# A change to a kernel

A Trainium2 kernel in raw Bass. Each change is traced through the code before it is run; then its result is given, and at the end why.

## The inputs

From the reference program:

~~~python
kernel_name = 'mk_prb_d1_jaxref_r8_8be2cf'
~~~

The reference program's inputs, by name, type and shape:

~~~text
L0_attn_x: float32 [16, 256, 128]
L0_attn_W_kv: float32 [128, 32]
L0_attn_g_kv: float32 [32]
L0_attn_W_kdec: float32 [32, 128]
L0_attn_W_vdec: float32 [32, 128]
L0_attn_W_q: float32 [128, 64]
L0_attn_W_qdec: float32 [64, 128]
L0_attn_W_krope: float32 [128, 512]
L0_attn_W_qrope: float32 [64, 512]
L0_attn_W_o: float32 [128, 128]
L0_ffn_Wg: float32 [128, 8]
L0_ffn_W1: float32 [8, 128, 512]
L0_ffn_b1: float32 [8, 512]
L0_ffn_W2: float32 [8, 512, 128]
L0_ffn_b2: float32 [8, 128]
L0_ffn_Ws1: float32 [128, 512]
L0_ffn_bs1: float32 [512]
L0_ffn_Ws2: float32 [512, 128]
L0_ffn_bs2: float32 [128]
~~~

## The kernel

This version passes the check below. Parts that the changes do not touch are left out, as marked.

~~~python
from contextlib import ExitStack
import concourse.bass as bass
from concourse import mybir
F32 = mybir.dt.float32
F32R = mybir.dt.float32r
BF16 = mybir.dt.bfloat16
ALU = mybir.AluOpType
ACT = mybir.ActivationFunctionType
AX = mybir.AxisListType
P = 128
B, T, C = 16, 256, 128
NT = T // P
TILES = B * NT
H, DC, DR = 16, 8, 32
D = DC + DR
HD = H * DC
RKV, RQ = 32, 64
E, F = 8, 512
FC = F // P
NE = E + 1
SCALE = float(D) ** -0.5
NEG = -1.0e30
KQ = 3 * D
KK = KQ + 2
GH = H // 2
GW = GH * DC
SMW = RKV + RQ + E
DIAG = P + DC
LN_EPS, RMS_EPS, TOP_EPS = 1e-5, 1e-6, 1e-9
SMALL_STEPS, ROT_STEPS = 13, 2 * (4 + 2)
INIT = 1 + NT * 2 + NT + 5
STEPS = H
SHIFT = 4
PV_LAG = 2
UNITS_AT = {
    1: (("t", 0, "q", 0), ("t", 0, "k", 0)), 2: (("t", 0, "q", 4), ("t", 0, "k", 4)),
    3: (("t", 0, "q", 8), ("t", 0, "k", 8)), 4: (("t", 0, "q", 12), ("t", 0, "k", 12)),
    5: (("t", 1, "q", 0), ("t", 1, "k", 0)), 6: (("s", 0), ("t", 1, "q", 4), ("s", 1), ("t", 1, "k", 4)),
    7: (("t", 1, "q", 8), ("s", 2), ("t", 1, "k", 8)), 8: (("t", 1, "q", 12), ("s", 3), ("t", 1, "k", 12), ("s", 4)),
    9: (), 10: (("s", 5), ("s", 6), ("s", 7)), 11: (("s", 8),), 12: (("s", 9), ("s", 10)),
    13: (("s", 11), ("s", 12)), 14: (("s", 13), ("s", 14)), 15: (("s", 15),)}
UNITS = [u for s in sorted(UNITS_AT) for u in UNITS_AT[s]]
MT_STEP = 1
PROJ_AT = {4: ("q", 0), 6: ("k", 0), 8: ("q", 1), 10: ("k", 1)}
ROT_AT = {s + 1: what for s, what in PROJ_AT.items()}
HIGH_AT = {s + 2: what for s, what in PROJ_AT.items()}
XT_STEP, SM_STEP, QK_STEP = 11, 12, 15
WO_STEP = SHIFT + PV_LAG + 2
B_UNITS = len(UNITS) + 1
B_FREES = len(UNITS) // 2
PROJ_UNITS = 4 * NT
def units_until(what):
    return UNITS.index(what) + 1
def by_dve(what):
    return what[0:3] == ("t", 0, "k")
def bank_of(what):
    return units_until(what) % 2
def uses_until(what, bank):
    return (units_until(what) + bank) // 2
def at_least(eng, sem, value):
    if isinstance(value, int) and value <= 0:
        return
    eng.wait_ge(sem, value)
def known(b, last=B - 1):
    return not isinstance(b, int) or 0 <= b <= last
class Chain:
    def __init__(self, eng, sem, b, per_batch):
        self.eng, self.sem, self.b, self.per, self.n = eng, sem, b, per_batch, 0
    def add(self, ins):
        self.n += 1
        ins.then_inc(self.sem, 1)
        return self.n
    def need(self, n=None):
        self.eng.wait_ge(self.sem, self.b * self.per + (self.n if n is None else n))
def build(nc, x, W_kv, g_kv, W_kdec, W_vdec, W_q, W_qdec, W_krope, W_qrope, W_o,
          Wg, W1, b1, W2, b2, Ws1, bs1, Ws2, bs2, rope, out):
    x_d = x.rearrange("b (j p) c -> p (b j) c", p=P)
    out_d = out.rearrange("b (j p) c -> p (b j) c", p=P)
    parts_d = nc.dram_tensor("xn_parts", (P, 2, B * T), F32R).ap()
    with ExitStack() as ctx:
        def sb(name, shape, dt):
            return ctx.enter_context(nc.sbuf_tensor(name, shape, dt))
        def sem(name):
            return ctx.enter_context(nc.semaphore(name))
        xres = sb("xres", [P, TILES, C], F32)
        lg = sb("lg", [P, TILES, E], F32)
        w2 = sb("w2", [P, NE, FC, C], F32)
        w1raw = sb("w1raw", [P, E, F], F32)
        bias1 = sb("bias1", [P, NE * FC], F32)
        b2x = sb("b2x", [NE, C], F32)
        wo = sb("wo", [HD, C], F32)
        wsm = sb("wsm", [P, 2 * P], F32R)
        wkr = sb("wkr", [P, 2, H * DR], F32R)
        wqa = sb("wqa", [2 * RQ, H, D], F32R)
        wqb = sb("wqb", [2 * RQ, H, D], F32R)
        wkv = sb("wkv", [3 * RKV, 2 * HD], F32R)
# ... lines 97 to 103 left out
        QK = sb("QK", [P, 2, 2, H, T], F32R)
        stk = {(s, j): sb(f"stk_{s}{j}", [P, H, KQ if s == "q" else KK], F32R)
               for s in "qk" for j in range(NT)}
        vpad = sb("vpad", [P, NT * H * P + P], F32)
        vraw = sb("vraw", [P, 2, NT, HD], F32)
        prob = sb("prob", [P, 4, 3 * P], F32)
        r = {s: sb(f"rot_{s}", [P, H, D], F32) for s in "qk"}
        t2 = sb("t2", [P, H, DR], F32)
        st6 = sb("st6", [P, NT, 6], F32)
# ... lines 113 to 157 left out
        banks = [ctx.enter_context(nc.psum_tensor(f"bank{i}", [P, 512], F32)) for i in range(8)]
        A_PS, B_PS, ST_PS, PV_PS = banks[0:2], banks[2:4], banks[4:6], banks[6:8]
        def diagonal(start):
            return vpad[:, start:start + GH * DIAG].rearrange("p (h c) -> p h c", c=DIAG)[:, :, 0:DC]
        def w1_part(e, part, start, n):
            return w1p[:, part, e * F + start:e * F + start + n] if e < E else ws1[:, part, start:start + n]
        N_X = 4
        XL = TILES // N_X
# ... lines 166 to 185 left out
        s_afill = sem("small_bank_filled")
        s_pfill = sem("projection_bank_filled")
        s_pfree = [sem(f"projection_bank{i}_free") for i in range(2)]
        s_bfill = sem("stack_bank_filled")
        s_bfree = [sem(f"stack_bank{i}_free") for i in range(2)]
        s_rot = {s: sem(f"rotated_{s}") for s in "qk"}
        s_kc = sem("key_content_ready")
        s_v = sem("values_ready")
        s_hi = {s: sem(f"high_{s}_stacked") for s in "qk"}
        s_dup = {s: sem(f"high_{s}_stacked_again") for s in "qk"}
        s_lo = {s: sem(f"low_{s}_stacked") for s in "qk"}
        s_nm = sem("negative_max_ready")
        s_mT = sem("max_rows_ready")
# ... lines 199 to 232 left out
        CHUNKS = TILES // 4
        WA_LOADS = 4 + 4 + 9 + 3
        WM_LOADS = 7
        def run_turns(eng, body):
            for b in (-3, -2, -1, 0, 1):
                body(b, b % 2)
            with eng.Fori(1, 6) as g:
                for par in range(2):
                    body(g * 2 + par, par)
            for b in (12, 13, 14, 15, 16):
                body(b, b % 2)
        def run_chunks(eng, body):
            body(0)
            with eng.Fori(1, CHUNKS // 2) as g:
                body(g)
        def stored_before(b, par):
            return 8 * (b - par)
        def scores_of(b, s):
            return (b, s - SHIFT) if s >= SHIFT else (b - 1, s - SHIFT + H)
        def values_of(b, s):
            return (b, s - SHIFT - PV_LAG) if s >= SHIFT + PV_LAG else (b - 1, s - SHIFT - PV_LAG + H)
        @block.sync
        def _(sp):
# ... lines 256 to 281 left out
            def turn(b, par):
                if known(b):
                    sp.wait_ge(s_mT, b + 1)
                    sp.dma_start(QK[KQ:KK, par, 0, :, :].bitcast(F32), mT[:, :].bitcast(F32)).then_inc(s_mrow, 16)
                if known(b + 3):
                    at = slice((b + 3) * T, (b + 4) * T) if isinstance(b, int) else bass.ds(sp.snap((b + 3) * T), T)
                    sp.wait_ge(s_xh, b + 4)
                    sp.wait_ge(s_xl, b + 4)
                    sp.wait_ge(s_x[0], 16)
                    sp.dma_start(parts_d[:, :, at].bitcast(F32), xhl[:, (par + 1) % 2, :, :].bitcast(F32)).then_inc(s_xst[(par + 1) % 2], 16)
# ... lines 292 to 297 left out
            def load_chunk(n, at):
                sp.dma_start(xc[n].bitcast(F32), parts_d[:, :, at].bitcast(F32)).then_inc(s_xc[n], 16)
            def store_chunk(g, n):
                m = (n + 1) * NE - 1
                at = slice((2 * g + n) * 4, (2 * g + n + 1) * 4) if isinstance(g, int) else \
                    bass.ds(sp.snap(g * 8 + 4 * n), 4)
                sp.wait_ge(s_comb[m % 2], g * NE + m // 2 + 1)
                sp.wait_ge(s_x[0], 16)
                sp.dma_start(out_d[:, at, :], xres[:, at, :]).then_inc(s_out, 16)
# ... lines 307 to 319 left out
        def _(pool):
# ... lines 321 to 346 left out
            def place(b, g, par):
                if g == 0:
                    pool.wait_ge(s_v, NT * (b + 1))
                at_least(pool, s_pv, (b - 1) * H + (g + 1) * GH)
                for j in range(NT):
                    nc.gpsimd.tensor_tensor(
                        diagonal((j * H + g * GH) * P),
                        vraw[:, par, j, g * GW:(g + 1) * GW].rearrange("p (h d) -> p h d", d=DC),
                        unit[:, 0:GH].unsqueeze(2).to_broadcast([P, GH, DC]), ALU.mult).then_inc(s_vp, 1)
            def stack(b, side, j):
                st = stk[side, j]
                again, low = (1, 2) if side == "q" else (2, 1)
                pool.wait_ge(s_hi[side], b * NT + j + 1)
                nc.gpsimd.tensor_tensor(st[:, :, low * D:(low + 1) * D], r[side][:, :, :], st[:, :, 0:D],
                                        ALU.subtract).then_inc(s_lo[side], 1)
                nc.gpsimd.tensor_tensor(st[:, :, again * D:(again + 1) * D], st[:, :, 0:D],
                                        unit[:, :].unsqueeze(2).to_broadcast([P, H, D]), ALU.mult).then_inc(s_dup[side], 1)
            def turn(b, par):
                for s in range(STEPS):
                    if known(b) and s == 0:
                        place(b, 0, par)
                    if known(b) and s == SHIFT + PV_LAG - 1:
                        place(b, 1, par)
                    if known(b + 2) and s in HIGH_AT:
                        stack(b + 2, *HIGH_AT[s])
                    if known(b + 3) and s == XT_STEP - 2:
                        pool.wait_ge(s_var, b + 4)
                        nc.gpsimd.tensor_tensor(rstd[:, :], rstd[:, :], mhalf[:, :], ALU.pow).then_inc(s_rstd, 1)
                    if known(b + 3) and s == SM_STEP + 1:
                        pool.wait_ge(s_ms, b + 4)
                        nc.gpsimd.tensor_tensor(rs[:, :], rs[:, :], mhalf[:, :], ALU.pow).then_inc(s_rs, 1)
            run_turns(pool, turn)
        @block.scalar
        def _(sc):
            act_f = nc.scalar.activation
            sc.wait_ge(s_const, 8)
            act_f(identr[:, :], ident[:, :], ACT.Copy).then_inc(s_cast, 1)
            act_f(identb[:, :], ident[:, :], ACT.Copy).then_inc(s_cast, 1)
            sc.wait_ge(s_biasT, 1)
            act_f(bias1[:, :], banks[1][:, 0:NE * FC], ACT.Copy).then_inc(s_bias, 1)
            def turn(b, par):
                for s in range(STEPS):
                    bb, h = scores_of(b, s)
                    if known(bb):
                        n = bb * H + h
                        sc.wait_ge(s_st, n + 1)
                        at_least(sc, s_pv, n - 3)
                        act_f(prob[:, h % 4, :], ST_PS[h % 2][:, 0:3 * P], ACT.Exp, scale=SCALE).then_inc(s_exp, 1)
                    bb, h = values_of(b, s)
                    if known(bb) and h % GH == GH - 1:
                        g = h // GH
                        rows = slice(g * GW, (g + 1) * GW)
                        sc.wait_ge(s_pv, bb * H + h + 1)
                        at_least(sc, s_oT, bb)
                        act_f(num[rows], PV_PS[g][0:GW, 0:T], ACT.Copy).then_inc(s_ev, 1)
                        act_f(den[rows], PV_PS[g][GW:2 * GW, 0:T], ACT.Copy).then_inc(s_ev, 1)
                    if s == MT_STEP and known(b):
                        sc.wait_ge(s_bfill, (b + 1) * B_UNITS)
                        at_least(sc, s_mrow, 16 * b)
                        act_f(mT[:, :], B_PS[0][0:2 * H, 0:T], ACT.Copy).then_inc(s_mT, 1)
                    if known(b + 1):
                        for what in UNITS_AT.get(s, ()):
                            if what[0] == "s" or by_dve(what):
                                continue
                            _, j, side, h0 = what
                            rows = KK if side == "k" else KQ
                            bank = bank_of(what)
                            sc.wait_ge(s_bfill, (b + 1) * B_UNITS + units_until(what))
                            at_least(sc, s_st, (b - 1) * H + h0 + 4)
                            act_f(QK[0:rows, (par + 1) % 2, "qk".index(side), h0:h0 + 4, j * P:(j + 1) * P],
                                  B_PS[bank][0:rows, :].rearrange("p (h t) -> p h t", h=4),
                                  ACT.Copy).then_inc(s_bfree[bank], 1)
                    if known(b + 2) and s in PROJ_AT:
                        side, j = PROJ_AT[s]
                        n = (b + 2) * NT + j
                        if side == "k":
                            sc.wait_ge(s_pfill, (b + 2) * PROJ_UNITS + 4 * j + 3)
                            at_least(sc, s_vp, 2 * NT * (b + 1))
                            act_f(vraw[:, par, j, :], banks[0][:, HD:2 * HD], ACT.Copy).then_inc(s_v, 1)
                            at_least(sc, s_lo["k"], n)
                            act_f(r["k"][:, :, 0:DC], banks[0][:, 0:HD].rearrange("p (h d) -> p h d", h=H),
                                  ACT.Copy).then_inc(s_pfree[0], 1)
                    if known(b + 2) and s in HIGH_AT:
                        side, j = HIGH_AT[s]
                        n = (b + 2) * NT + j
                        if side == "k":
                            sc.wait_ge(s_pfree[0], (b + 2) * 4 + 2 * j + 2)
                        sc.wait_ge(s_rot[side], n + 1)
                        at_least(sc, s_bfill, (b + 1) * B_UNITS + units_until(("t", j, side, H - 4)) if known(b + 1) else 0)
                        act_f(stk[side, j][:, :, 0:D], r[side][:, :, :], ACT.Copy).then_inc(s_hi[side], 1)
                    if known(b + 3) and s == XT_STEP:
                        sc.wait_ge(s_afill, (b + 3) * 3 + 1)
                        at_least(sc, s_xst[(par + 1) % 2], stored_before(b + 3, (par + 1) % 2))
                        at_least(sc, s_pfill, (b + 2) * PROJ_UNITS)
                        act_f(xhl[:, (par + 1) % 2, 0, :], banks[0][:, 0:T], ACT.Copy).then_inc(s_xh, 1)
                    if known(b + 3) and s == SM_STEP:
                        sc.wait_ge(s_afill, (b + 3) * 3 + 2)
                        at_least(sc, s_small, b + 3)
                        act_f(smt[:, :, :], banks[1][:, :].rearrange("p (j c) -> p j c", j=NT)[:, :, 0:SMW],
                              ACT.Copy).then_inc(s_smh, 1)
                    if known(b + 3) and s == QK_STEP:
                        sc.wait_ge(s_afill, (b + 3) * 3 + 3)
                        at_least(sc, s_pfill, (b + 3) * PROJ_UNITS)
                        act_f(qsT[:, :, :], banks[0][:, 0:T].rearrange("p (j t) -> p j t", j=NT),
                              ACT.Copy).then_inc(s_smT, 1)
                        act_f(ksT[:, :, :], banks[0][0:3 * RKV, T:2 * T].rearrange("p (j t) -> p j t", j=NT),
                              ACT.Copy).then_inc(s_smT, 1)
                    if isinstance(b, int) and b == B - 1:
                        if s == 2:
                            sc.wait_ge(s_rt, 1)
                            act_f(pr, pr, ACT.Exp).then_inc(s_exr, 1)
                        if 5 <= s < 5 + E:
                            e = s - 5
                            if e == 0:
                                sc.wait_ge(s_wm, 16 * WM_LOADS)
                                sc.wait_ge(s_st, (B - 1) * H)
                            act_f(w1_part(e, 0, 0, F), w1raw[:, e, :], ACT.Copy).then_inc(s_w1h, 1)
            run_turns(sc, turn)
            sc.wait_ge(s_ws, 16)
            act_f(w1_part(E, 0, 0, F), ws1raw, ACT.Copy).then_inc(s_w1h, 1)
            def chunks(g):
                for n in range(2):
                    sc.wait_ge(s_cwt, g * 2 + n + 1)
                    act_f(cwT[:, :], banks[7][0:NE, :], ACT.Copy).then_inc(s_cwe, 1)
                    for e in range(NE):
                        m = n * NE + e
                        for c in range(FC):
                            k = e * FC + c
# ... lines 475 to 481 left out
        def _(dve):
            V = nc.vector
# ... lines 484 to 505 left out
            def normalise(b, steps):
                i = b * NT
                at_least(dve, c_a, b * SMALL_STEPS)
                at_least(dve, s_xn, b * NT)
                for n in range(N_X):
                    if not isinstance(b, int) or n == i // XL:
                        dve.wait_ge(s_x[n], 16)
                for j in range(NT):
                    at = slice(i + j, i + j + 1) if isinstance(b, int) else bass.ds(i + j, 1)
                    steps.add(V.bn_stats(st6[:, j, :], xres[:, at, :]))
                steps.need()
                steps.add(V.memset(pace[:, :], 0.0))
                for j in range(NT):
                    steps.add(V.bn_aggr(mv[:, j, :], st6[:, j, :]))
                steps.need()
                V.tensor_scalar(rstd[:, :], mv[:, :, 1], LN_EPS, None, ALU.add).then_inc(s_var, 1)
            def normalised(b):
                i = b * NT
                dve.wait_ge(s_rstd, b + 1)
                at_least(dve, s_afill, 3 * b - 2)
                for j in range(NT):
                    at = slice(i + j, i + j + 1) if isinstance(b, int) else bass.ds(i + j, 1)
                    V.tensor_scalar(xn[:, j:j + 1, :], xres[:, at, :], mv[:, j, 0:1], rstd[:, j:j + 1],
                                    ALU.subtract, ALU.mult).then_inc(s_xn, 1)
            def small_products(b, steps):
                low = banks[1][:, :].rearrange("p (j c) -> p j c", j=NT)
                dve.wait_ge(s_smh, b + 1)
                at = slice(b * NT, (b + 1) * NT) if isinstance(b, int) else bass.ds(b * NT, NT)
                steps.add(V.tensor_tensor(lg[:, at, :], low[:, :, P + RKV + RQ:P + SMW], smt[:, :, RKV + RQ:SMW], ALU.add))
                steps.add(V.tensor_tensor(smt[:, :, 0:RKV + RQ], low[:, :, P:P + RKV + RQ],
                                          smt[:, :, 0:RKV + RQ], ALU.add))
                steps.need()
                kv, qc = smt[:, :, 0:RKV], smt[:, :, RKV:RKV + RQ]
                steps.add(V.tensor_tensor(sq[:, :, :], kv, kv, ALU.mult))
                at_least(dve, s_afill, 3 * b)
                steps.add(V.tensor_copy(qs[:, :, 0, :], qc))
                steps.need()
                steps.add(V.tensor_reduce(ss[:, :], sq[:, :, :], AX.X, ALU.add))
                steps.need()
                V.tensor_scalar(rs[:, :], ss[:, :], 1.0 / RKV, RMS_EPS, ALU.mult, ALU.add).then_inc(s_ms, 1)
            def small_stacks(b, steps):
                kv, qc = smt[:, :, 0:RKV], smt[:, :, RKV:RKV + RQ]
                dve.wait_ge(s_rs, b + 1)
                steps.add(V.tensor_tensor(kv, kv, rs[:, :].unsqueeze(2).to_broadcast([P, NT, RKV]), ALU.mult))
                steps.need()
                steps.add(V.tensor_copy(ks[:, :, 0:3:2, :], kv.unsqueeze(2).to_broadcast([P, NT, 2, RKV])))
                steps.need()
                steps.add(V.tensor_tensor(ks[:, :, 1, :], kv, ks[:, :, 0, :], ALU.subtract))
                V.tensor_tensor(qs[:, :, 1, :], qc, qs[:, :, 0, :], ALU.subtract).then_inc(s_small, 1)
            def rotate(b, side, j, steps):
                n = b * NT + j
                out = r[side]
                at_least(dve, s_hi[side], n)
                at_least(dve, s_lo[side], n)
                at_least(dve, s_rot["k" if side == "q" else "q"], n if side == "q" else n + 1)
                if side == "q":
                    for half in range(2):
                        hs = slice(half * GH, (half + 1) * GH)
                        bank = 1 - half
                        dve.wait_ge(s_pfill, b * PROJ_UNITS + 4 * j + half + 1)
                        ps = banks[bank][:, 0:GH * D].rearrange("p (h d) -> p h d", h=GH)
                        steps.add(V.tensor_tensor(out[:, hs, :], ps,
                                                  cosx[:, j, :].unsqueeze(1).to_broadcast([P, GH, D]), ALU.mult))
                        turned(ps[:, :, DC:D], hs, j, steps, bank)
                else:
                    dve.wait_ge(s_pfill, b * PROJ_UNITS + 4 * j + 4)
                    ps = banks[1][:, :].rearrange("p (h d) -> p h d", h=H)
                    steps.add(V.tensor_tensor(out[:, :, DC:D], ps,
                                              cosx[:, j, DC:D].unsqueeze(1).to_broadcast([P, H, DR]), ALU.mult))
                    turned(ps, slice(0, H), j, steps, 1)
                steps.need()
                dve.wait_ge(s_pfree[1], b * 4 + 2 * j + (1 if side == "q" else 2))
                if side == "q":
                    dve.wait_ge(s_pfree[0], b * 4 + 2 * j + 1)
                V.tensor_tensor(out[:, :, DC:D], out[:, :, DC:D], t2[:, :, :], ALU.add).then_inc(s_rot[side], 1)
            def turned(ps, hs, j, steps, bank):
                hh, n = DR // 2, hs.stop - hs.start
                steps.add(V.tensor_tensor(t2[:, hs, 0:hh], ps[:, :, hh:DR],
                                          sins[:, j, 0:hh].unsqueeze(1).to_broadcast([P, n, hh]), ALU.mult))
                V.tensor_tensor(t2[:, hs, hh:DR], ps[:, :, 0:hh],
                                sins[:, j, hh:DR].unsqueeze(1).to_broadcast([P, n, hh]), ALU.mult)\
                    .then_inc(s_pfree[bank], 1)
            def place_stack(b, what, par):
                _, j, side, h0 = what
                rows = KK if side == "k" else KQ
                bank = bank_of(what)
                dve.wait_ge(s_bfill, b * B_UNITS + units_until(what))
                at_least(dve, s_st, (b - 2) * H + h0 + 4)
                V.tensor_copy(QK[0:rows, par, "qk".index(side), h0:h0 + 4, j * P:(j + 1) * P],
                              B_PS[bank][0:rows, :].rearrange("p (h t) -> p h t", h=4)).then_inc(s_bfree[bank], 1)
            def router():
                steps = Chain(dve, c_rt, 0, 0)
                bc = lambda t: t.unsqueeze(2).to_broadcast([P, TILES, E])
                top, tot, inv = rsm[:, 0, :], rsm[:, 1, :], rsm[:, 2, :]
                dve.wait_ge(c_a, B * SMALL_STEPS)
                for side in "qk":
                    dve.wait_ge(s_rot[side], TILES)
                    dve.wait_ge(s_hi[side], TILES)
                    dve.wait_ge(s_lo[side], TILES)
                steps.add(V.tensor_reduce(top, lg[:, :, :], AX.X, ALU.max))
                steps.need()
                V.tensor_tensor(pr, lg[:, :, :], bc(top), ALU.subtract).then_inc(s_rt, 1)
                dve.wait_ge(s_exr, 1)
                steps.add(V.tensor_reduce(tot, pr, AX.X, ALU.add))
                steps.need()
                steps.add(V.reciprocal(inv, tot))
                steps.need()
                steps.add(V.tensor_tensor(pr, pr, bc(inv), ALU.mult))
                steps.need()
                for q in range(TILES // 8):
                    ts = slice(8 * q, 8 * q + 8)
                    mine = pr[:, ts, :].unsqueeze(3).to_broadcast([P, 8, E, E])
                    other = pr[:, ts, :].unsqueeze(2).to_broadcast([P, 8, E, E])
                    steps.add(V.tensor_tensor(cmp_gt, other, mine, ALU.is_gt))
                    steps.add(V.tensor_tensor(cmp_eq, other, mine, ALU.is_equal))
                    steps.need()
                    steps.add(V.tensor_tensor(cmp_eq, cmp_eq, tri8[:, :, :].unsqueeze(1).to_broadcast([P, 8, E, E]), ALU.mult))
# ... lines 623 to 639 left out
            def turn(b, par):
                small = Chain(dve, c_a, b + 3, SMALL_STEPS)
                rot = Chain(dve, c_r, b + 2, ROT_STEPS)
                for s in range(STEPS):
                    if known(b - 1) and s == SHIFT + PV_LAG:
                        dve.wait_ge(s_ev, 4 * b)
                        V.reciprocal(den, den).then_inc(c_c, 1)
                        dve.wait_ge(c_c, b)
                        at_least(dve, s_wo, b - 1)
                        V.tensor_tensor(oT[:, :], num, den, ALU.mult).then_inc(s_oT, 1)
                    if known(b - 1) and s == WO_STEP + 1:
                        dve.wait_ge(s_wo, b)
                        at = slice((b - 1) * NT, b * NT) if isinstance(b, int) else bass.ds((b - 1) * NT, NT)
                        V.tensor_tensor(xres[:, at, :], PV_PS[1][:, 0:T].rearrange("p (j c) -> p j c", j=NT),
                                        xres[:, at, :], ALU.add).then_inc(s_acc, 1)
                    if known(b + 2) and s in ROT_AT:
                        rotate(b + 2, *ROT_AT[s], rot)
                    if known(b + 1):
                        for what in UNITS_AT.get(s, ()):
                            if by_dve(what):
                                place_stack(b + 1, what, (par + 1) % 2)
                        for what in UNITS_AT.get(s, ()):
                            if what[0] == "t":
                                continue
                            h, bank = what[1], bank_of(what)
                            dve.wait_ge(s_bfill, (b + 1) * B_UNITS + units_until(what))
                            ps = B_PS[bank]
                            V.tensor_reduce(mx[:, 0, h:h + 1], ps[:, 0:P], AX.X, ALU.max).then_inc(c_b, 1)
                            V.tensor_reduce(mx[:, 1, h:h + 1], ps[:, T:2 * T], AX.X, ALU.max).then_inc(s_bfree[bank], 1)
                        if s == max(UNITS_AT):
                            dve.wait_ge(c_b, (b + 2) * H)
                            for i in range(2):
                                dve.wait_ge(s_bfree[i], (b + 2) * B_FREES)
                            at_least(dve, s_bfill, (b + 1) * B_UNITS)
                            V.tensor_scalar(nhl[:, :, 0, :], mx[:, :, :], -1.0, None, ALU.mult).then_inc(c_n, 1)
                            dve.wait_ge(c_n, b + 2)
                            V.scalar_tensor_tensor(out=nhl[:, :, 1, :], in0=mx[:, :, :], scalar=-1.0,
                                                   in1=nhl[:, :, 0, :], op0=ALU.mult, op1=ALU.subtract).then_inc(s_nm, 1)
                    if known(b + 3):
                        if s == XT_STEP - 3:
                            normalise(b + 3, small)
                        if s == XT_STEP - 1:
                            normalised(b + 3)
                        if s == XT_STEP:
                            dve.wait_ge(s_xh, b + 4)
                            V.tensor_tensor(xhl[:, (par + 1) % 2, 1, :], banks[0][:, 0:T], xhl[:, (par + 1) % 2, 0, :],
                                            ALU.subtract).then_inc(s_xl, 1)
                        if s == SM_STEP:
                            small_products(b + 3, small)
                        if s == SM_STEP + 2:
                            small_stacks(b + 3, small)
                    if isinstance(b, int) and b == B - 1:
                        if s == 0:
                            router()
                        if 5 <= s < 5 + E:
                            e = s - 5
                            dve.wait_ge(s_w1h, e + 1)
                            V.tensor_tensor(w1_part(e, 1, 0, F), w1raw[:, e, :], w1_part(e, 0, 0, F),
                                            ALU.subtract).then_inc(s_w1l, 1)
                assert not known(b + 3) or small.n == SMALL_STEPS, small.n
                assert not known(b + 2) or rot.n == ROT_STEPS, rot.n
            run_turns(dve, turn)
            dve.wait_ge(s_w1h, NE)
            V.tensor_tensor(w1_part(E, 1, 0, F), ws1raw, w1_part(E, 0, 0, F), ALU.subtract).then_inc(s_w1l, 1)
            dve.wait_ge(s_acc, B)
            def chunks(g):
                for n in range(2):
                    for i in range(2):
                        at_least(dve, s_comb[i], g * NE)
                    at_least(dve, c_m, g * (2 * NE * 3))
                    chunk = bass.ds(g * 8 + 4 * n, 4)
                    V.tensor_copy(cwc[:, n, :, :], cw[:, chunk, :]).then_inc(s_cw, 1)
                    dve.wait_ge(s_cw, g * 2 + n + 1)
                    dve.wait_ge(s_b2, g * 2 + n + 1)
                    V.tensor_tensor(xres[:, chunk, :], banks[6][:, :].rearrange("p (i c) -> p i c", i=4),
                                    xres[:, chunk, :], ALU.add).then_inc(s_b2a, 1)
                    dve.wait_ge(s_b2a, g * 2 + n + 1)
                    for e in range(NE):
                        m = n * NE + e
                        dve.wait_ge(s_l2[m % 2], g * NE + m // 2 + 1)
                        if e:
                            dve.wait_ge(c_m, (g * 2 * NE + m) * 3)
                            dve.wait_ge(s_comb[(m - 1) % 2], g * NE + (m - 1) // 2 + 1)
                        for i in range(4):
                            tile = xres[:, bass.ds(g * 8 + 4 * n + i, 1), :].squeeze(1)
                            V.scalar_tensor_tensor(out=tile, in0=banks[4 + m % 2][:, i * P:(i + 1) * P],
                                                   scalar=cwc[:, n, i, e:e + 1], in1=tile, op0=ALU.mult,
                                                   op1=ALU.add).then_inc(c_m if i < 3 else s_comb[m % 2], 1)
            run_chunks(dve, chunks)
        @block.tensor
        def _(pe):
# ... lines 731 to 737 left out
            def head_scores(b, h, par):
                ps, n = ST_PS[h % 2], b * H + h
                q, k = QK[0:KK, par, 0, h, :], QK[0:KK, par, 1, h, :]
                if h == 0:
                    pe.wait_ge(s_mrow, 16 * (b + 1))
                at_least(pe, s_exp, n - 1)
                mm(ps[:, P:3 * P], k[:, P:T], q, start=True, stop=False, skip_group_check=True)
                mm(ps[:, T:3 * P], identb[:, :], mask_kq[:, :], start=False, stop=True, skip_group_check=True)
                mm(ps[:, 0:T], k[:, 0:P], q, start=True, stop=False, skip_group_check=True)
                mm(ps[:, 0:P], identb[:, :], mask_kq[:, :], start=False, stop=True,
                   skip_group_check=True).then_inc(s_st, 1)
            def head_values(b, h):
                g, ps = h // GH, PV_PS[h // GH]
                if h % GH == 0:
                    pe.wait_ge(s_vp, (2 * b + g + 1) * NT)
                    at_least(pe, s_ev, 4 * b - 2 + 2 * g)
                    if g == 1:
                        at_least(pe, s_acc, b)
                pe.wait_ge(s_exp, b * H + h + 1)
                p = prob[:, h % 4, :]
                mm(ps[:, 0:T], vpad[:, h * P:(h + 1) * P], p[:, 0:T], start=(h % GH == 0), stop=False)
                mm(ps[:, P:T], vpad[:, (H + h) * P:(H + h + 1) * P], p[:, T:3 * P],
                   start=False, stop=(h % GH == GH - 1)).then_inc(s_pv, 1)
            def output_projection(b):
                pe.wait_ge(s_oT, b + 1)
                for j in range(NT):
                    ins = mm(PV_PS[1][:, j * P:(j + 1) * P], oT[:, j * P:(j + 1) * P], wo[:, :], start=True, stop=True)
                ins.then_inc(s_wo, 1)
            def turn_stacks(b, what):
                _, j, side, h0 = what
                rows = KK if side == "k" else KQ
                u, bank = UNITS.index(what), bank_of(what)
                if h0 == 0:
                    pe.wait_ge(s_dup[side], b * NT + j + 1)
                    pe.wait_ge(s_lo[side], b * NT + j + 1)
                at_least(pe, s_bfree[bank], b * B_FREES + u // 2)
                if u == 1:
                    at_least(pe, s_mT, b)
                for i in range(4):
                    ins = nc.tensor.transpose(B_PS[bank][0:rows, i * P:(i + 1) * P].bitcast(F32R),
                                              stk[side, j][:, h0 + i, 0:rows], identr[:, :])
                ins.then_inc(s_bfill, 1)
            def scores_for_max(b, what, par):
                h, u, bank = what[1], UNITS.index(what), bank_of(what)
                ps = B_PS[bank]
                q, k = QK[0:KQ, par, 0, h, :], QK[0:KQ, par, 1, h, :]
                last = max((("t", j, side, h // 4 * 4) for j in range(NT) for side in "qk"), key=UNITS.index)
                for i in range(2):
                    n = max(u // 2 if i == bank else 0, uses_until(last, i) if h % 4 == 0 else 0)
                    if n:
                        pe.wait_ge(s_bfree[i], b * B_FREES + n)
                mm(ps[:, 0:T], q[:, 0:P], k, start=True, stop=False, skip_group_check=True)
                mm(ps[:, T:2 * T], q[:, P:T], k, start=False, stop=False, skip_group_check=True)
                diag = ps[:, :].rearrange("p (a c) -> p a c", a=4)[:, 0:4:3, :]
                mm(diag, identb[:, :], mask_qk[:, :].unsqueeze(1).to_broadcast([P, 2, P]), start=False, stop=True,
                   skip_group_check=True).then_inc(s_bfill, 1)
            def turn_maxima(b):
                pe.wait_ge(s_nm, b + 1)
                pe.wait_ge(s_bfree[0], (b + 1) * B_FREES)
                for j in range(NT):
                    ins = nc.tensor.transpose(B_PS[0][0:2 * H, j * P:(j + 1) * P].bitcast(F32R),
                                              nhl[:, j, :, :].rearrange("p a h -> p (a h)"), identr[:, :])
                ins.then_inc(s_bfill, 1)
            def project(b, side, j, par):
                k0 = b * 4 + 2 * j
                qrow, kvrow = qsT[:, j, :], ksT[:, j, :]
                xh, xl = (xhl[:, par, a, j * P:(j + 1) * P] for a in range(2))
                pe.wait_ge(s_smT, 2 * (b + 1))
                if side == "q":
                    for half in range(2):
                        bank = 1 - half
                        at_least(pe, s_pfree[bank], k0)
                        hs = slice(half * GH, (half + 1) * GH)
                        ps = banks[bank][:, 0:GH * D]
                        mm(ps, qrow, wqa[:, hs, :].rearrange("p h d -> p (h d)"), start=True, stop=False)
                        mm(ps, qrow, wqb[:, hs, :].rearrange("p h d -> p (h d)"), start=False, stop=True)\
                            .then_inc(s_pfill, 1)
                else:
                    pe.wait_ge(s_pfree[0], k0 + 1)
                    mm(banks[0][:, 0:2 * HD], kvrow, wkv[:, :], start=True, stop=True).then_inc(s_pfill, 1)
                    pe.wait_ge(s_pfree[1], k0 + 1)
                    mm(banks[1][:, :], xh, wkr[:, 0, :], start=True, stop=False)
                    mm(banks[1][:, :], xl, wkr[:, 0, :], start=False, stop=False)
                    mm(banks[1][:, :], xh, wkr[:, 1, :], start=False, stop=True).then_inc(s_pfill, 1)
            def values_and_projection(b, s):
                bb, h = values_of(b, s)
                if known(bb):
                    head_values(bb, h)
                if s == WO_STEP and known(b - 1):
                    output_projection(b - 1)
            def turn(b, par):
                for s in range(STEPS):
                    bb, h = scores_of(b, s)
                    if known(bb):
                        head_scores(bb, h, par if s >= SHIFT else (par + 1) % 2)
                    if s == MT_STEP and known(b):
                        turn_maxima(b)
                    for i, what in enumerate(UNITS_AT.get(s, ())):
                        if i == 1:
                            values_and_projection(b, s)
                        if known(b + 1):
                            if what[0] == "t":
                                turn_stacks(b + 1, what)
                            else:
                                scores_for_max(b + 1, what, (par + 1) % 2)
                    if len(UNITS_AT.get(s, ())) < 2:
                        values_and_projection(b, s)
                    if known(b + 2) and s in PROJ_AT:
                        project(b + 2, *PROJ_AT[s], par)
                    if known(b + 3):
                        if s == XT_STEP:
                            pe.wait_ge(s_xn, NT * (b + 4))
                            at_least(pe, s_pfree[0], 4 * (b + 3))
                            for j in range(NT):
                                ins = nc.tensor.transpose(banks[0][:, j * P:(j + 1) * P], xn[:, j, :], ident[:, :])
                            ins.then_inc(s_afill, 1)
                        if s == SM_STEP:
                            pe.wait_ge(s_xl, b + 4)
                            at_least(pe, s_pfree[1], 4 * (b + 3))
                            for j in range(NT):
                                for a in range(2):
                                    ins = mm(banks[1][:, j * T:(j + 1) * T],
                                             xhl[:, (par + 1) % 2, a, j * P:(j + 1) * P], wsm[:, :],
                                             start=(a == 0), stop=(a == 1))
                            ins.then_inc(s_afill, 1)
                        if s == QK_STEP:
                            pe.wait_ge(s_small, b + 4)
                            for j in range(NT):
# ... lines 866 to 872 left out
            for i in range(2):
                pe.wait_ge(s_pfree[i], 4 * B)
                pe.wait_ge(s_bfree[i], B_FREES * B)
            pe.wait_ge(s_exp, H * B)
            pe.wait_ge(s_ev, 4 * B)
            pe.wait_ge(s_acc, B)
            def hidden(g, n, e):
                m = n * NE + e
                if n == 0 and e in (0, E):
                    pe.wait_ge(s_w1l, E if e == 0 else NE)
                if e == 0:
                    pe.wait_ge(s_xc[n], (g + 1) * 16)
                for c in range(FC):
                    at_least(pe, s_act[c], g * (2 * NE) + m)
                    for i, (w, a) in enumerate(((0, 0), (0, 1), (1, 0))):
                        ins = mm(banks[c][:, :], w1_part(e, w, c * P, P), xc[n][:, a, :], start=(i == 0), stop=(i == 2))
                    ins.then_inc(s_l1, 1)
            def expert_out(g, n, e):
                m = n * NE + e
                pe.wait_ge(s_act[FC - 1], g * (2 * NE) + m + 1)
                at_least(pe, s_comb[m % 2], g * NE + m // 2)
                for i in range(4):
                    for c in range(FC):
                        ins = mm(banks[4 + m % 2][:, i * P:(i + 1) * P], act[:, m % 2, c, i * P:(i + 1) * P],
                                 w2[:, e, c, :], start=(c == 0), stop=(c == FC - 1))
                ins.then_inc(s_l2[m % 2], 1)
# ... lines 899 to 916 left out
_INS = ['L0_attn_x', 'L0_attn_W_kv', 'L0_attn_g_kv', 'L0_attn_W_kdec', 'L0_attn_W_vdec', 'L0_attn_W_q',
        'L0_attn_W_qdec', 'L0_attn_W_krope', 'L0_attn_W_qrope', 'L0_attn_W_o', 'L0_ffn_Wg', 'L0_ffn_W1',
        'L0_ffn_b1', 'L0_ffn_W2', 'L0_ffn_b2', 'L0_ffn_Ws1', 'L0_ffn_bs1', 'L0_ffn_Ws2', 'L0_ffn_bs2']
def rope_table(np):
    inv_freq = 1.0 / 10000.0 ** (np.arange(0, DR, 2, dtype=np.float32) / DR)
    freqs = np.outer(np.arange(T, dtype=np.float32), inv_freq)
    cos, sin = np.cos(freqs), np.sin(freqs)
    return np.concatenate([np.ones((T, DC)), cos, cos, -sin, sin], -1).astype(np.float32)
def kernel(**inputs):
    import numpy as np
# ... lines 927 to 930 left out
    for name in _INS:
        a = np.ascontiguousarray(inputs[name])
        arrays[f"in_{name}"] = a
        args.append(nc.dram_tensor(f"in_{name}", a.shape, mybir.dt.from_np(a.dtype), kind="ExternalInput").ap())
    table = rope_table(np)
    arrays["in_rope"] = table
    args.append(nc.dram_tensor("in_rope", table.shape, F32, kind="ExternalInput").ap())
    args.append(nc.dram_tensor("out", (B, T, C), F32, kind="ExternalOutput").ap())
    build(nc, *args)
    r = run_bass_kernel_spmd(nc, [arrays], core_ids=[0])
    return r.results[0]["out"]
~~~

## The check

Each version is built for the chip and then run in the instruction-level simulator with its race detector on. The run must end, and the outputs must be finite and agree with the reference within bounds. A version can fail by a data race, a semaphore race, a deadlock, NaN or inf, wrong values, a read of memory that it has not written, or a refusal by the build. The simulator fills memory that was never written with NaN and refuses most reads of bytes that still belong to an earlier tile. The race detector takes semaphore waits and drains, with what follows from them, as order. Queue order serves between TensorE's matmuls and transposes, except in the row-tile case below; on another engine it does not order a compute instruction's write after an earlier compute instruction's read, whatever the distance. It also counts as data races, when nothing orders them, two engines on one PSUM bank and 32-partition quadrant, reads included; two matmuls from different row tiles of one tiling mode into one bank and quadrant; and two Pool instructions in which different Q7 cores both read or both write the same 16 partitions, the cores being counted from each operand's start partition. A wait on an engine's compute instruction covers its earlier compute instructions. Most reads of SBUF or PSUM bytes last written under another tensor's name are refused, padding included.

## Change 1, to the kernel above

~~~diff
--- before.py
+++ after.py
@@ -33,18 +33,18 @@
 SHIFT = 4
 PV_LAG = 2
 UNITS_AT = {
-    1: (("t", 0, "q", 0), ("t", 0, "k", 0)), 2: (("t", 0, "q", 4), ("t", 0, "k", 4)),
-    3: (("t", 0, "q", 8), ("t", 0, "k", 8)), 4: (("t", 0, "q", 12), ("t", 0, "k", 12)),
-    5: (("t", 1, "q", 0), ("t", 1, "k", 0)), 6: (("s", 0), ("t", 1, "q", 4), ("s", 1), ("t", 1, "k", 4)),
-    7: (("t", 1, "q", 8), ("s", 2), ("t", 1, "k", 8)), 8: (("t", 1, "q", 12), ("s", 3), ("t", 1, "k", 12), ("s", 4)),
-    9: (), 10: (("s", 5), ("s", 6), ("s", 7)), 11: (("s", 8),), 12: (("s", 9), ("s", 10)),
-    13: (("s", 11), ("s", 12)), 14: (("s", 13), ("s", 14)), 15: (("s", 15),)}
+    1: (("t", 0, "q", 0), ("t", 0, "q", 4)), 2: (("t", 0, "q", 8), ("t", 1, "q", 0)),
+    3: (("t", 1, "q", 4), ("t", 1, "q", 8)), 4: (("t", 0, "q", 12), ("t", 1, "q", 12)),
+    5: (("t", 0, "k", 0), ("t", 0, "k", 4)), 6: (("t", 0, "k", 8), ("t", 0, "k", 12)),
+    7: (("t", 1, "k", 0), ("t", 1, "k", 4)), 8: (("t", 1, "k", 8), ("s", 0), ("t", 1, "k", 12)),
+    9: (("s", 1), ("s", 2)), 10: (("s", 3), ("s", 4)), 11: (("s", 5), ("s", 6)), 12: (("s", 7), ("s", 8)),
+    13: (("s", 9), ("s", 10)), 14: (("s", 11), ("s", 12), ("s", 13)), 15: (("s", 14), ("s", 15))}
 UNITS = [u for s in sorted(UNITS_AT) for u in UNITS_AT[s]]
 MT_STEP = 1
-PROJ_AT = {4: ("q", 0), 6: ("k", 0), 8: ("q", 1), 10: ("k", 1)}
+PROJ_AT = {2: ("q", 0), 4: ("q", 1), 6: ("k", 0), 8: ("k", 1)}
 ROT_AT = {s + 1: what for s, what in PROJ_AT.items()}
 HIGH_AT = {s + 2: what for s, what in PROJ_AT.items()}
-XT_STEP, SM_STEP, QK_STEP = 11, 12, 15
+XT_STEP, SM_STEP, QK_STEP = 9, 11, 14
 WO_STEP = SHIFT + PV_LAG + 2
 B_UNITS = len(UNITS) + 1
 B_FREES = len(UNITS) // 2
@@ -52,7 +52,9 @@
 def units_until(what):
     return UNITS.index(what) + 1
 def by_dve(what):
-    return what[0:3] == ("t", 0, "k")
+    return any(what == UNITS_AT[s][1] for s in (1, 2, 4, 6))
+def order_of(side, j):
+    return list(PROJ_AT.values()).index((side, j))
 def bank_of(what):
     return units_until(what) % 2
 def uses_until(what, bank):
@@ -420,7 +422,7 @@
                         side, j = PROJ_AT[s]
                         n = (b + 2) * NT + j
                         if side == "k":
-                            sc.wait_ge(s_pfill, (b + 2) * PROJ_UNITS + 4 * j + 3)
+                            sc.wait_ge(s_pfill, (b + 2) * PROJ_UNITS + 2 * order_of(side, j) + 1)
                             at_least(sc, s_vp, 2 * NT * (b + 1))
                             act_f(vraw[:, par, j, :], banks[0][:, HD:2 * HD], ACT.Copy).then_inc(s_v, 1)
                             at_least(sc, s_lo["k"], n)
@@ -430,7 +432,7 @@
                         side, j = HIGH_AT[s]
                         n = (b + 2) * NT + j
                         if side == "k":
-                            sc.wait_ge(s_pfree[0], (b + 2) * 4 + 2 * j + 2)
+                            sc.wait_ge(s_pfree[0], (b + 2) * 4 + order_of(side, j) + 1)
                         sc.wait_ge(s_rot[side], n + 1)
                         at_least(sc, s_bfill, (b + 1) * B_UNITS + units_until(("t", j, side, H - 4)) if known(b + 1) else 0)
                         act_f(stk[side, j][:, :, 0:D], r[side][:, :, :], ACT.Copy).then_inc(s_hi[side], 1)
@@ -557,26 +559,28 @@
                 out = r[side]
                 at_least(dve, s_hi[side], n)
                 at_least(dve, s_lo[side], n)
-                at_least(dve, s_rot["k" if side == "q" else "q"], n if side == "q" else n + 1)
+                order = order_of(side, j)
+                for other in "qk":
+                    at_least(dve, s_rot[other], b * NT + sum(order_of(other, i) < order for i in range(NT)))
                 if side == "q":
                     for half in range(2):
                         hs = slice(half * GH, (half + 1) * GH)
                         bank = 1 - half
-                        dve.wait_ge(s_pfill, b * PROJ_UNITS + 4 * j + half + 1)
+                        dve.wait_ge(s_pfill, b * PROJ_UNITS + 2 * order + half + 1)
                         ps = banks[bank][:, 0:GH * D].rearrange("p (h d) -> p h d", h=GH)
                         steps.add(V.tensor_tensor(out[:, hs, :], ps,
                                                   cosx[:, j, :].unsqueeze(1).to_broadcast([P, GH, D]), ALU.mult))
                         turned(ps[:, :, DC:D], hs, j, steps, bank)
                 else:
-                    dve.wait_ge(s_pfill, b * PROJ_UNITS + 4 * j + 4)
+                    dve.wait_ge(s_pfill, b * PROJ_UNITS + 2 * order + 2)
                     ps = banks[1][:, :].rearrange("p (h d) -> p h d", h=H)
                     steps.add(V.tensor_tensor(out[:, :, DC:D], ps,
                                               cosx[:, j, DC:D].unsqueeze(1).to_broadcast([P, H, DR]), ALU.mult))
                     turned(ps, slice(0, H), j, steps, 1)
                 steps.need()
-                dve.wait_ge(s_pfree[1], b * 4 + 2 * j + (1 if side == "q" else 2))
+                dve.wait_ge(s_pfree[1], b * 4 + order + 1)
                 if side == "q":
-                    dve.wait_ge(s_pfree[0], b * 4 + 2 * j + 1)
+                    dve.wait_ge(s_pfree[0], b * 4 + order + 1)
                 V.tensor_tensor(out[:, :, DC:D], out[:, :, DC:D], t2[:, :, :], ALU.add).then_inc(s_rot[side], 1)
             def turned(ps, hs, j, steps, bank):
                 hh, n = DR // 2, hs.stop - hs.start
@@ -680,7 +684,7 @@
                             normalise(b + 3, small)
                         if s == XT_STEP - 1:
                             normalised(b + 3)
-                        if s == XT_STEP:
+                        if s == XT_STEP + 1:
                             dve.wait_ge(s_xh, b + 4)
                             V.tensor_tensor(xhl[:, (par + 1) % 2, 1, :], banks[0][:, 0:T], xhl[:, (par + 1) % 2, 0, :],
                                             ALU.subtract).then_inc(s_xl, 1)
@@ -799,7 +803,7 @@
                                               nhl[:, j, :, :].rearrange("p a h -> p (a h)"), identr[:, :])
                 ins.then_inc(s_bfill, 1)
             def project(b, side, j, par):
-                k0 = b * 4 + 2 * j
+                k0 = b * 4 + order_of(side, j)
                 qrow, kvrow = qsT[:, j, :], ksT[:, j, :]
                 xh, xl = (xhl[:, par, a, j * P:(j + 1) * P] for a in range(2))
                 pe.wait_ge(s_smT, 2 * (b + 1))
@@ -813,9 +817,9 @@
                         mm(ps, qrow, wqb[:, hs, :].rearrange("p h d -> p (h d)"), start=False, stop=True)\
                             .then_inc(s_pfill, 1)
                 else:
-                    pe.wait_ge(s_pfree[0], k0 + 1)
+                    pe.wait_ge(s_pfree[0], k0)
                     mm(banks[0][:, 0:2 * HD], kvrow, wkv[:, :], start=True, stop=True).then_inc(s_pfill, 1)
-                    pe.wait_ge(s_pfree[1], k0 + 1)
+                    pe.wait_ge(s_pfree[1], k0)
                     mm(banks[1][:, :], xh, wkr[:, 0, :], start=True, stop=False)
                     mm(banks[1][:, :], xl, wkr[:, 0, :], start=False, stop=False)
                     mm(banks[1][:, :], xh, wkr[:, 1, :], start=False, stop=True).then_inc(s_pfill, 1)
~~~

### Trace

1. The hunks in order.
- `UNITS_AT`: new order of the 24 transpose and score units. It touches `B_PS` banks, `s_bfill`, `s_bfree`, `QK` and `stk`.
- `PROJ_AT`: becomes q0, q1, k0, k1 at steps 2, 4, 6, 8. `ROT_AT` becomes 3, 5, 7, 9 and `HIGH_AT` becomes 4, 6, 8, 10. It touches banks 0 and 1, `r`, `stk`, `s_rot`, `s_hi` and `s_lo`.
- `XT_STEP, SM_STEP, QK_STEP`: 9, 11, 14.
- `by_dve`: second units of steps 1, 2, 4, 6; `order_of` is new.
- ScalarE projection: the `s_pfill` count uses `order_of`.
- ScalarE high copy: the `s_pfree[0]` count uses `order_of`.
- `rotate`: `s_rot`, `s_pfill` and `s_pfree` counts.
- DVE `xhl` low part moves to `XT_STEP + 1`, step 10.
- `project`: `k0` and the two k-side waits.

Correction on the first item: 16 "t" and 16 "s" units make 32 units, not 24, so `B_UNITS` is 33 and `B_FREES` 16, as before.

2. Unit numbering. u0 t0q0, u1 t0q4, u2 t0q8, u3 t1q0, u4 t1q4, u5 t1q8, u6 t0q12, u7 t1q12, u8 to u11 t0k, u12 t1k0, u13 t1k4, u14 t1k8, u15 s0, u16 t1k12, then s1 at u17 up to s15 at u31. `bank_of` gives bank 1 to even u and bank 0 to odd u. DVE drains u1, u3, u7 and u11, all in bank 0; ScalarE drains u5, u9 and u13 there. Can the two engines' increments of `s_bfree[0]` meet one wait in either order? Each refill waits `b * B_FREES + u // 2`: u3 needs 1, u5 needs 2, u7 needs 3. Each drain waits for its own fill, so the increments form a single file.

3. Score units against their inputs. s0 (u15, bank 0): the last needed stack is t1k0, u12. Bank 0 needs max(7, 13//2) = 7 frees, bank 1 needs 14//2 = 7, which covers u12. s4 (u20) has last t1k4 (u13): bank 0 needs 7, bank 1 needs 10. s12 (u28) has last t1k12 (u16): bank 0 needs 8, bank 1 needs 14, where 9 would cover u16. All inputs are in place. `if u == 1` with `s_mT` still guards bank 0, where `turn_maxima` writes.

4. `QK` reuse. In turn b, head 15 of batch b-1 is scored at step 3, and the h0 = 12 units begin at step 4 with a wait for exactly that count. The h0 = 8 units at steps 2, 3 need head 11, finished in the turn before. No backward wait arises.

5. `stk` reuse. The q0 high copy at step 4 waits u6 (step 4, units loop earlier on ScalarE); q1 at 6 waits u7 (step 4); k0 at 8 waits u11 (step 6); k1 at 10 waits u16 (step 8). These waits cover the transposes that read the old stack.

6. Turn b = -3 for batch 0: normalise at 6, Pool power at 7, `normalised` at 8, transpose and `s_xh` at 9, `s_xl` at 10, small products at 11, Pool at 12, small stacks at 13, qsT and ksT at 14. DVE's late read of `banks[0]` at step 10 precedes `s_small` on the same engine; the QK fill waits `s_small`, and a wait on an engine's compute instruction covers its earlier compute instructions. That is ordered, and `s_smT` reaches 2.

7. Turn b = -2, projections of batch 0. Step 2: PE fills q0, `s_pfill` 1, 2. Step 3: DVE rotates, both `s_pfree` reach 1, `s_rot["q"]` 1. Step 4: PE fills q1 (pfree >= 1), `s_pfill` 4; ScalarE copies high q0, `s_hi["q"]` 1; Pool gives `s_lo["q"]` 1. Step 5: DVE needs `s_hi["q"]` >= 1 and `s_lo["q"]` >= 1, both met; pfree go to 2. Step 6: k0, PE waits pfree >= 2, `s_pfill` 6. ScalarE waits 0 + 2*2 + 1 = 5, and `at_least(sc, s_lo["k"], 0)` is skipped; it writes `r["k"]`, pfree[0] = 3. Then high q1. Step 7: DVE waits `s_pfill` 6, and `s_rot["k"]` becomes 1. The renumbered counts agree.

8. Step 8 of the same turn. Two blocks on ScalarE are now active: `PROJ_AT[8]` is ("k", 1) and `HIGH_AT[8]` is ("k", 0). The code tests `s in PROJ_AT` first. There n = 0*2 + 1 = 1. After `sc.wait_ge(s_pfill, 7)` and the `vraw` copy comes `at_least(sc, s_lo["k"], n)`, a wait for 1. Who raises `s_lo["k"]` to 1? Pool's `stack(0, "k", 0)`, which opens with `pool.wait_ge(s_hi[side], b * NT + j + 1)`, that is `s_hi["k"]` >= 1. Who raises `s_hi["k"]`? Only `act_f(stk[side, j][:, :, 0:D], ...).then_inc(s_hi[side], 1)` in ScalarE's `HIGH_AT` block, which for k0 stands after the blocked wait in the same step.

9. Could `s_lo["k"]` hold an extra count? Some Pool and turn lines are left out. The router's wait for `TILES` = 32 on `s_lo`, and `rotate`'s n, fit one increment per (batch, j) with none spare; an extra one would also break the wait's purpose of keeping k0's `r["k"]` until subtracted. Before the change k0's high copy was at step 8 and k1's projection at 10, so the cycle did not exist. The Trainium skill states that the ScalarE queue is strict FIFO, so the later high copy cannot overtake the wait.

10. Consequences. PE's k1 fill may complete (`s_pfill` 8), but `s_pfree[0]` stays at 3. DVE at step 9 waits `s_hi["k"]` >= 1. Pool waits on the same. ScalarE waits on Pool. PE stops at `XT_STEP` for pfree[0] >= 4. The q side has no such ring: ScalarE's `PROJ_AT` block does nothing for q, and DVE at step 5 waits on ScalarE's step 4.

11. Weighing. Steps 2 to 7 show no unordered access before this point. The ring ScalarE projection k1, Pool low k0, ScalarE high k0 closes in the first turn that projects, on every schedule and independently of timing. The forecast is a deadlock at batch 0, before any output is stored.

Verdict before the run: it deadlocks (chance of passing: 3 in 100).

### Result

The version deadlocked.

~~~text
DeadlockException: Deadlock detected!
simulate(): machine quiescent with 22 timeline(s) still parked — deadlock:
  core 0 I-2356: parked on SemWait { wait: SyncWait { sync_type: semaphore, id: 136, ant_name: Some("high_k_stacked"), wait_mode: sem_ge_imm, wait_value: Some(1), wait_reg: None }, receive_overhead_ns: 11 }
  core 0 I-285: parked on SemWait { wait: SyncWait { sync_type: semaphore, id: 136, ant_name: Some("high_k_stacked"), wait_mode: sem_ge_imm, wait_value: Some(1), wait_reg: None }, receive_overhead_ns: 35 }
  core 0 I-4445: parked on SemWait { wait: SyncWait { sync_type: semaphore, id: 126, ant_name: Some("projection_bank0_free"), wait_mode: sem_ge_imm, wait_value: Some(4), wait_reg: None }, receive_overhead_ns: 29 }
[cut]
~~~

## Trying a fix

Steps 8 and 10 found this: two timelines parked on `high_k_stacked` for 1 are DVE's and Pool's; the one on `projection_bank0_free` for 4 is PE's. The message is cut before ScalarE. ScalarE must issue `HIGH_AT` before `PROJ_AT`, keeping the wait that protects `r["k"]`.

~~~diff
--- before.py
+++ after.py
@@ -419,4 +419,12 @@
                                   B_PS[bank][0:rows, :].rearrange("p (h t) -> p h t", h=4),
                                   ACT.Copy).then_inc(s_bfree[bank], 1)
+                    if known(b + 2) and s in HIGH_AT:
+                        side, j = HIGH_AT[s]
+                        n = (b + 2) * NT + j
+                        if side == "k":
+                            sc.wait_ge(s_pfree[0], (b + 2) * 4 + order_of(side, j) + 1)
+                        sc.wait_ge(s_rot[side], n + 1)
+                        at_least(sc, s_bfill, (b + 1) * B_UNITS + units_until(("t", j, side, H - 4)) if known(b + 1) else 0)
+                        act_f(stk[side, j][:, :, 0:D], r[side][:, :, :], ACT.Copy).then_inc(s_hi[side], 1)
                     if known(b + 2) and s in PROJ_AT:
                         side, j = PROJ_AT[s]
@@ -429,12 +437,4 @@
                             act_f(r["k"][:, :, 0:DC], banks[0][:, 0:HD].rearrange("p (h d) -> p h d", h=H),
                                   ACT.Copy).then_inc(s_pfree[0], 1)
-                    if known(b + 2) and s in HIGH_AT:
-                        side, j = HIGH_AT[s]
-                        n = (b + 2) * NT + j
-                        if side == "k":
-                            sc.wait_ge(s_pfree[0], (b + 2) * 4 + order_of(side, j) + 1)
-                        sc.wait_ge(s_rot[side], n + 1)
-                        at_least(sc, s_bfill, (b + 1) * B_UNITS + units_until(("t", j, side, H - 4)) if known(b + 1) else 0)
-                        act_f(stk[side, j][:, :, 0:D], r[side][:, :, :], ACT.Copy).then_inc(s_hi[side], 1)
                     if known(b + 3) and s == XT_STEP:
                         sc.wait_ge(s_afill, (b + 3) * 3 + 1)
~~~

At step 8 the k0 high copy needs only `s_pfree[0]` 3 from ScalarE's step 6 and `s_rot["k"]` 1 from DVE's step 7. It lets Pool raise `s_lo["k"]`, so the k1 copy raises `s_pfree[0]` to 4. In later turns the `s_bfill` wait names u11, filled at step 6. No count changes. The remaining risk is a second fault in the new unit order or in left-out lines; the printed waits show none. Chance of passing: 85 in 100.

The patched version passed the check.

The patched version passed in the simulator (not run on a chip), which confirms the swap of the two blocks. It cures the ring and keeps the wait on `s_lo["k"]` and the whole change. It gives up k1's `vraw` copy ahead of k0's high copy. "ScalarE must issue `HIGH_AT` before `PROJ_AT`" is too strong: k0's high copy has only to precede k1's wait on `s_lo["k"]`. At step 6 either order is free of the ring.

## Why change 1 failed

The rule comes from the Trainium skill and from the code: ScalarE's queue is strict FIFO, so a wait on it must not depend, directly or through another engine, on an instruction that stands later in the same queue. The earlier kernel had k0's high copy at step 8 and k1's projection at step 10, so the order of the two blocks did not matter there. A chip would hang too, since these are real semaphore waits.

The trace in hindsight. The forecast was right. Steps 8 and 9 decided it, and step 10 followed the ring to the other engines.

Step 9's doubt about an extra `s_lo["k"]` increment in left-out lines is settled by the deadlock. Steps 2 to 6 looked for a fault in the new unit order, in the reuse of `QK` and `stk`, and in the late read of `banks[0]`; the patched version keeps all of these and passes.

To carry over. When a step table is changed, write out each engine's instructions in their new order, and check that no wait depends, directly or through another engine, on a signal that stands later in the same queue. Two table-keyed blocks of one engine that now fall in the same step, where the block written first waits for what the later one signals, are such a case.
